# A change to a kernel

A Trainium2 kernel in raw Bass. Each change is traced through the code before it is run; then its result is given, and at the end why.

## The inputs

The reference program's inputs, by name, type and shape:

~~~text
x: float32 [64, 32, 128]
ctx_2048: float32 [64, 257, 256]
L0_xattn_w_qkv: float32 [384, 128]
L0_xattn_w_proj: float32 [128, 128]
L0_xattn_b_proj: float32 [128]
L0_attn_time_maa_x: float32 [1, 1, 128]
L0_attn_time_maa_w: float32 [1, 1, 128]
L0_attn_time_maa_k: float32 [1, 1, 128]
L0_attn_time_maa_v: float32 [1, 1, 128]
L0_attn_time_maa_r: float32 [1, 1, 128]
L0_attn_time_maa_g: float32 [1, 1, 128]
L0_attn_time_maa_w1: float32 [128, 160]
L0_attn_time_maa_w2: float32 [5, 32, 128]
L0_attn_time_decay: float32 [1, 1, 128]
L0_attn_time_decay_w1: float32 [128, 64]
L0_attn_time_decay_w2: float32 [64, 128]
L0_attn_time_faaaa: float32 [16, 8]
L0_attn_W_r: float32 [128, 128]
L0_attn_W_k: float32 [128, 128]
L0_attn_W_v: float32 [128, 128]
L0_attn_W_g: float32 [128, 128]
L0_attn_W_o: float32 [128, 128]
L0_attn_ln_w: float32 [128]
L0_attn_ln_b: float32 [128]
L0_ffn_gate_w: float32 [128, 8]
L0_ffn_Wg: float32 [8, 128, 352]
L0_ffn_Wu: float32 [8, 128, 352]
L0_ffn_Wd: float32 [8, 352, 128]
L0_ffn_Sg: float32 [128, 176]
L0_ffn_Su: float32 [128, 176]
L0_ffn_Sd: float32 [176, 128]
~~~

## The kernel

This version passes the check below. Parts that the changes do not touch are left out, as marked.

~~~python
from contextlib import ExitStack
import concourse.bass as bass
from concourse import mybir
F32 = mybir.dt.float32
F32R = mybir.dt.float32r
ALU = mybir.AluOpType
ACT = mybir.ActivationFunctionType
AX = mybir.AxisListType
BF16 = mybir.dt.bfloat16
I32 = mybir.dt.int32
P = 128
C = 128
# ... lines 13 to 15 left out
BLK = 512
NB = B * N // BLK
TPB = BLK // P
SPB = BLK // N
# ... lines 20 to 30 left out
E = 8
I = 352
# ... lines 33 to 37 left out
DROW = 384
# ... lines 39 to 44 left out
FFN_W_DMAS = 10
# ... lines 46 to 49 left out
def perceiver_layer(nc, t, out):
# ... lines 51 to 53 left out
    with ExitStack() as whole:
# ... lines 55 to 58 left out
        psum = whole.enter_context(nc.psum_tensor("psum", [P, 8, BLK], F32))
# ... lines 60 to 71 left out
        ident = sb("ident", [P, P])
# ... lines 73 to 84 left out
        w_gate = sb("w_gate", [P, E, I])
        w_up = sb("w_up", [P, E, I])
        w_down = sb("w_down", [P, E * DROW])
# ... lines 88 to 91 left out
        s_ffn_w_in = sem("s_ffn_w_in")
# ... lines 93 to 146 left out
        def ln_scalar_evacuate(act, which, banks, blocks):
            for n in blocks:
                act.wait_ge(s_ln_turned, NB * which + n + 1)
                nc.scalar.copy(ln_T[:, BLK * n:BLK * n + BLK], bank[banks[n % 2]][:]).then_inc(s_ln_T, 1)
# ... lines 151 to 156 left out
        def ln_tensor(pe, which, banks, blocks=range(NB)):
            for n in blocks:
                pe.wait_ge(s_ln_norm, NB * which + n + 1)
                if n >= 2:
                    pe.wait_ge(s_ln_T, NB * which + n - 1)
                for k in range(TPB):
                    last = pe.transpose(bank[banks[n % 2]][:, P * k:P * k + P], x_cen[:, TPB * n + k, :], ident[:])
                last.then_inc(s_ln_turned, 1)
        with ExitStack() as scope:
# ... lines 166 to 187 left out
            pT = sb("pT", [P, 2, 2, BLK], scope)
            pT_own = sb("pT_own", [P, 2, BLK], scope)
# ... lines 190 to 265 left out
            def _(sp):
# ... lines 267 to 305 left out
                def expert_weights(turn):
                    if turn == 1:
                        sp.dma_start(w_gate[:], t["L0_ffn_Wg"].rearrange("e h i -> h e i")).then_inc(s_ffn_w_in, 16)
                    elif turn == 2:
                        sp.dma_start(w_up[:], t["L0_ffn_Wu"].rearrange("e h i -> h e i")).then_inc(s_ffn_w_in, 16)
                    elif turn == 3:
                        for k, (start, size) in enumerate(expert_chunks(I)):
                            sp.dma_start(w_down[:].rearrange("p (e k c) -> p e k c", e=E, c=C)[0:size, :, k, :],
                                         t["L0_ffn_Wd"][:, start:start + size, :].rearrange("e i c -> i e c")).then_inc(s_ffn_w_in, 16)
                    else:
                        sp.dma_start(gate_w[:], t["L0_ffn_gate_w"]).then_inc(s_ffn_w_in, 16)
                        sp.dma_start(ws_gate[:], t["L0_ffn_Sg"]).then_inc(s_ffn_w_in, 16)
                        sp.dma_start(ws_up[:], t["L0_ffn_Su"]).then_inc(s_ffn_w_in, 16)
                        for k, (start, size) in enumerate(expert_chunks(IS)):
                            sp.dma_start(ws_down[0:size, k, :], t["L0_ffn_Sd"][start:start + size, :]).then_inc(s_ffn_w_in, 16)
# ... lines 321 to 335 left out
            def _(pool):
# ... lines 337 to 348 left out
                link(g.memset(ident[:], 0.0))
                g.affine_select(out=ident[:], in_=ident[:], compare_op=ALU.not_equal, fill=1.0, base=0,
# ... lines 351 to 427 left out
            def _(act):
                def projected(n):
                    act.wait_ge(s_proj, 3 * n + 1)
                    nc.scalar.copy(qT[:, BLK * n:BLK * n + BLK], bank[2][:]).then_inc(s_qT, 1)
# ... lines 432 to 491 left out
            def _(pe):
                pe.wait_ge(s_w_in, 64)
                pe.wait_ge(s_masks, 1)
                for k in range(4):
                    last = pe.transpose(bank[6][:, P * k:P * k + P], w_rows[:, k, :], ident[:])
                last.then_inc(s_w_turned, 1)
                pe.transpose(bank[7][:, 0:B], k_left[:], ident[0:B, 0:B]).then_inc(s_w_turned, 1)
                def project(n):
                    cols = slice(BLK * n, BLK * n + BLK)
# ... lines 501 to 504 left out
                    if n + 1 < NB:
                        ln_tensor(pe, 0, (0, 1), [n + 1])
# ... lines 507 to 512 left out
                    for k in range(TPB):
                        last = pe.matmul(bank[4 + n % 2][:, C * k:C * k + C], ln_T[:, BLK * n + P * k:BLK * n + P * k + P],
                                         w_T[:, 2, :], start=True, stop=True)
                    last.then_inc(s_proj, 1)
                ln_tensor(pe, 0, (0, 1), [0])
# ... lines 518 to 520 left out
                def keys(b, u):
# ... lines 522 to 526 left out
                    for c in range(KC):
                        last = pe.transpose(KEY_OUT[:, P * c:P * c + P], k_in[:, u, c, :], ident[:])
                    last.then_inc(s_keys, 1)
                def turn_probs(b, par, h):
                    for k in range(2):
                        for c in range(KC):
                            last = pe.transpose(bank[PT_BANK[h]][:, P * (2 * k + c):P * (2 * k + c) + P],
                                                probs_of(par, 2 * h + k)[:, P * c:P * c + P], ident[:])
                    return last
                def turn_own(b, par):
                    for gr in range(G):
                        last = pe.transpose(OWN_BANK[0:OWN_ROWS, P * gr:P * gr + P], probs_own(par, gr), ident[:])
# ... lines 539 to 602 left out
                for n in range(NB):
# ... lines 604 to 606 left out
                    for k in range(TPB):
                        last = pe.matmul(bank[n % 2][:, C * k:C * k + C], attn_T[:, BLK * n + P * k:BLK * n + P * k + P],
# ... lines 609 to 611 left out
            def _(v):
# ... lines 613 to 618 left out
                nc.vector.tensor_reduce(query_of[:], ident[:].rearrange("p (q n) -> p n q", n=N), AX.X, ALU.add)
                nc.vector.tensor_reduce(place_in_head[:], ident[:].rearrange("p (h d) -> p d h", h=H), AX.X, ALU.add)
# ... lines 621 to 656 left out
        w_split = {(name, part): whole.enter_context(nc.sbuf_tensor(f"{name}_{part}", shape, F32R))
# ... lines 658 to 661 left out
        def weight_parts(name, e):
            routed, shared = {"gate": (w_gate, ws_gate), "up": (w_up, ws_up)}[name]
# ... lines 664 to 669 left out
        with ExitStack() as scope:
# ... lines 671 to 676 left out
            value_high = scope.enter_context(nc.sbuf_tensor("value_high", [P, BLK], F32R))
            value_low = scope.enter_context(nc.sbuf_tensor("value_low", [P, BLK], F32R))
# ... lines 679 to 681 left out
            diff = tile("diff", [P, 2, BLK])
            mixed_x = tile("mixed_x", [P, BLK])
            mix_hidden = tile("mix_hidden", [P, BLK])
            small_hidden = tile("small_hidden", [TD + TM, BLK])
            decay_hidden, mix_hidden_last = small_hidden[0:TD, :], small_hidden[TD:TD + TM, :]
            mix_part = tile("mix_part", [P, 2, BLK])
            mixed = tile("mixed", [P, 2, 5, BLK])
            decay = tile("decay", [P, 2, BLK])
            recep = tile("recep", [P, 2, BLK])
            key = tile("key", [P, 2, BLK])
            gate = tile("gate", [P, 2, BLK])
            bonus_in = tile("bonus_in", [P, BLK])
            bonus = tile("bonus", [P, 2, BLK])
            kv = tile("kv", [P, 2, BLK])
            state = tile("state", [P, LAG + 1, BLK])
            read = tile("read", [P, LAG + 1, BLK])
# ... lines 698 to 714 left out
            PROD, Y, POST = (4, 5), bank[6], bank[7]
            SEQ, WITHIN = "p (s n) -> p s n", N
            def mixing(n):
                return [("hidden", n)] + [("mix", n, f) for f in range(5)]
# ... lines 719 to 755 left out
            def _(sp):
# ... lines 757 to 760 left out
            def _(pool):
# ... lines 762 to 772 left out
                g.tensor_tensor(centre[:], ident[:], same_head_mean[:], ALU.subtract)
# ... lines 774 to 776 left out
                for s in order:
                    n = s[1]
                    par = n % 2
                    if s[0] == "mix":
# ... lines 781 to 784 left out
                        g.tensor_tensor(mixed[:, par, f, :], mix_part[:, (5 * n + f) % 2, :],
                                        ln_T[:, BLK * n:BLK * n + BLK], ALU.add).then_inc(s_mixed, 1)
# ... lines 787 to 807 left out
                    elif s[0] == "gated":
                        pool.wait_ge(s_y_affine, n + 1)
                        pool.wait_ge(s_gate, n + 1)
                        if n:
                            pool.wait_ge(s_out, n)
                        g.tensor_tensor(y_gated[:], y_affine[:], gate[:, par], ALU.mult).then_inc(s_y_gated, 1)
            @block.scalar
            def _(act):
                ln_scalar_square(act, 1, range(NB - 1))
                ln_scalar_evacuate(act, 1, (0, 1), [0])
                ln_scalar_square(act, 1, [NB - 1])
                ln_scalar_evacuate(act, 1, (0, 1), range(1, NB))
                act.wait_ge(s_params_turned, 1)
                nc.scalar.copy(params[:], bank[2][:, 0:NPAR]).then_inc(s_params, 1)
                for s in order:
                    n = s[1]
                    par = n % 2
                    if s[0] == "hidden":
                        act.wait_ge(s_hidden, n + 1)
                        if n:
                            act.wait_ge(s_mix, 5 * n)
                        nc.scalar.activation(mix_hidden[:], HIDDEN[:], ACT.Tanh)
                        nc.scalar.activation(mix_hidden_last, HIDDEN_LAST[0:TM, :], ACT.Tanh).then_inc(s_hidden_out, 1)
                    elif s[0] == "project":
                        act.wait_ge(s_prod, prod_no[(s[2], n)] + 1)
                        source = prod_bank((s[2], n))
                        if s[2] == "decay1":
                            act.wait_ge(s_params, 1)
                            nc.scalar.activation(decay_hidden, source[0:TD, :], ACT.Tanh).then_inc(s_dhidden, 1)
                        elif s[2] == "r":
                            if n >= 2:
                                act.wait_ge(s_read, D * (n - 1))
                            nc.scalar.copy(recep[:, par], source).then_inc(s_recep, 1)
                        elif s[2] == "k":
                            if n >= 2:
                                act.wait_ge(s_kv, D * (n - 1))
                            nc.scalar.copy(key[:, par], source).then_inc(s_key, 1)
                        elif s[2] == "v":
                            if n:
                                act.wait_ge(s_bonus, n)
                                act.wait_ge(s_value_low, n)
                                act.wait_ge(s_prod, prod_no[("state", n - 1, D - 1)] + 1)
                            nc.scalar.copy(value_high[:], source)
                            nc.scalar.copy(value[:], source).then_inc(s_value, 1)
                        elif s[2] == "decay2":
                            nc.scalar.activation(decay_exp[:], source, ACT.Exp,
                                                 bias=params[:, PAR_DECAY:PAR_DECAY + 1]).then_inc(s_dexp, 1)
                            act.wait_ge(s_dexp, n + 1)
                            if n >= 2:
                                act.wait_ge(s_state, D * (n - 1))
                            nc.scalar.activation(decay[:, par], decay_exp[:], ACT.Exp, scale=-1.0).then_inc(s_decay, 1)
                        else:
                            if n >= 2:
                                act.wait_ge(s_y_gated, n - 1)
                            nc.scalar.activation(gate[:, par], source, ACT.Silu).then_inc(s_gate, 1)
                    elif s[0] == "state" and D * n + s[2] < len(splits):
                        act.wait_ge(s_ffn_w_in, 16 * FFN_W_DMAS)
                        exact, high, low = weight_parts(*splits[D * n + s[2]])
                        nc.scalar.copy(high, exact).then_inc(s_w_high, 1)
                    elif s[0] == "centre":
                        act.wait_ge(s_y, D * n + D)
                        if n:
                            act.wait_ge(s_y_norm, n)
                        nc.scalar.copy(y_cen[:], Y).then_inc(s_y_cen, 1)
                        if n:
                            act.wait_ge(s_var, n)
                        nc.scalar.activation(y_sq[:], Y, ACT.Square).then_inc(s_y_sq, 1)
                    elif s[0] == "variance":
                        act.wait_ge(s_var, n + 1)
                        act.wait_ge(s_read_zero, 1)
                        if n:
                            act.wait_ge(s_y_norm, n)
                        nc.scalar.activation(y_rstd[:], POST, ACT.Ln, bias=gn_eps[:]).then_inc(s_y_log, 1)
                        act.wait_ge(s_y_log, n + 1)
                        nc.scalar.activation(y_rstd[:], y_rstd[:], ACT.Exp, scale=-0.5).then_inc(s_y_rstd, 1)
                    elif s[0] == "norm":
                        act.wait_ge(s_y_norm, n + 1)
                        if n:
                            act.wait_ge(s_y_gated, n)
                        nc.scalar.activation(y_affine[:], y_norm[:], ACT.Identity, scale=params[:, PAR_LN_W:PAR_LN_W + 1],
# ... lines 888 to 896 stand in the diff
                            "k": (s_key, n + 1), "v": (s_value, n + 1), "g": (s_gate, n + 1),
                            "bonus": (s_bonus, n + 1), "state": (s_kv, D * n + key_[-1] + 1)}[key_[0]]
                by_no = {no: key_ for key_, no in prod_no.items()}
                def bank_free(key_):
                    no = prod_no[key_]
                    if no >= 2:
                        pe.wait_ge(*freed_by(by_no[no - 2]))
                def product(key_, lhsT, rhs, rows=P):
                    bank_free(key_)
                    pe.matmul(prod_bank(key_)[0:rows, :], lhsT, rhs, start=True, stop=True).then_inc(s_prod, 1)
# ... lines 907 to 912 stand in the diff
                            pe.wait_ge(s_ln_T, 2 * NB)
                            pe.wait_ge(s_params, 1)
                        else:
                            pe.wait_ge(s_hidden_out, n)
                        pe.matmul(HIDDEN, mix_w1[:, 0:4 * TM], mixed_x[:], start=True, stop=True)
                        pe.matmul(HIDDEN_LAST[0:TM, :], mix_w1[:, 4 * TM:5 * TM], mixed_x[:], start=True, stop=True).then_inc(s_hidden, 1)
                    elif s[0] == "mix":
                        f = s[2]
                        m = 5 * n + f
                        pe.wait_ge(s_hidden_out, n + 1)
                        if m >= 2:
                            pe.wait_ge(s_mix_out, m - 1)
                        rows = slice(TM * f, TM * f + TM)
                        w2, hid = (mix_w2[rows, :], mix_hidden[rows, :]) if f < 4 else (mix_w2_last, mix_hidden_last)
                        pe.matmul(bank[MIX[m % 2]], w2, hid, start=True, stop=True).then_inc(s_mix, 1)
                    elif s[0] == "project":
                        if s[2] == "decay1":
                            pe.wait_ge(s_mixed, 5 * n + 1)
                            product(("decay1", n), decay_w1[:], mixed[:, par, 0, :], TD)
                        elif s[2] == "decay2":
                            pe.wait_ge(s_dhidden, n + 1)
                            product(("decay2", n), decay_w2[:], decay_hidden)
                        else:
                            w, f = {"r": (W_R, 3), "k": (W_K, 1), "v": (W_V, 2), "g": (W_G, 4)}[s[2]]
                            pe.wait_ge(s_mixed, 5 * n + f + 1)
                            product((s[2], n), w_time[:, w, :], mixed[:, par, f, :])
                    elif s[0] == "bonus":
                        pe.wait_ge(s_bonus_in, n + 1)
                        product(s, same_head[:], bonus_in[:])
                    elif s[0] == "state":
                        pe.wait_ge(s_spread_value, 1)
                        pe.wait_ge(s_value_low, n + 1)
                        bank_free(s)
                        pe.matmul(prod_bank(s), spread_value[:, s[2], :], value_high[:], start=True, stop=False)
                        pe.matmul(prod_bank(s), spread_value[:, s[2], :], value_low[:], start=False, stop=True).then_inc(s_prod, 1)
                    elif s[0] == "y":
                        j = s[2]
                        q = D * n + j
                        pe.wait_ge(s_tocolumn, 1)
                        pe.wait_ge(s_read, q + 1)
                        if j == 0 and n:
                            pe.wait_ge(s_y_sq, n)
                        pe.matmul(Y, to_column[:, j, :], read[:, q % (LAG + 1)], start=(j == 0), stop=(j == D - 1)).then_inc(s_y, 1)
                    elif s[0] == "add_bonus":
                        pe.wait_ge(s_bonus, n + 1)
                        pe.matmul(Y, centre[:], bonus[:, par], start=False, stop=False)
                    elif s[0] == "variance":
                        pe.wait_ge(s_y_sq, n + 1)
                        if n:
                            pe.wait_ge(s_x2, n)
                        pe.matmul(POST, same_head_mean[:], y_sq[:], start=True, stop=True).then_inc(s_var, 1)
                    elif s[0] == "output":
                        pe.wait_ge(s_y_log, n + 1)
                        pe.wait_ge(s_y_gated, n + 1)
                        for k in range(TPB):
                            last = pe.matmul(POST[:, C * k:C * k + C], y_gated[:, P * k:P * k + P], w_time[:, W_O, :],
                                             start=True, stop=True)
                        last.then_inc(s_out, 1)
            @block.vector
            def _(v):
                ln_vector(v, 1)
                v.wait_ge(s_params, 1)
                for s in order:
                    n = s[1]
                    par = n % 2
                    cols = slice(BLK * n, BLK * n + BLK)
                    if s[0] == "shift":
                        v.wait_ge(s_ln_T, NB + n + 1)
                        x = ln_T[:, cols].rearrange(SEQ, n=N)
                        dx = diff[:, par].rearrange(SEQ, n=N)
                        if n >= 2:
                            v.wait_ge(s_mix_out, 5 * (n - 1))
                        nc.vector.tensor_tensor(dx[:, :, 1:N], x[:, :, 0:N - 1], x[:, :, 1:N], ALU.subtract)
                        nc.vector.tensor_scalar(dx[:, :, 0:1], x[:, :, 0:1], -1.0, None, ALU.mult).then_inc(s_diff, 1)
                        v.wait_ge(s_diff, n + 1)
                        if n:
                            v.wait_ge(s_hidden, n)
                        nc.vector.scalar_tensor_tensor(mixed_x[:], diff[:, par], params[:, PAR_X:PAR_X + 1],
                                                       ln_T[:, cols], ALU.mult, ALU.add).then_inc(s_mixed_x, 1)
                    elif s[0] == "mix":
# ... lines 993 to 1032 left out
                    elif s[0] == "output":
                        v.wait_ge(s_out, n + 1)
                        tiles = slice(TPB * n, TPB * n + TPB)
                        nc.vector.tensor_tensor(x_res[:, tiles, :], x_res[:, tiles, :],
                                                POST.rearrange("p (t c) -> p t c", c=C), ALU.add).then_inc(s_x2, 1)
# ... lines 1038 to 1040 left out
        with ExitStack() as scope:
# ... lines 1042 to 1083 left out
            sh_silu = tile("sh_silu", [P, 2, BLK])
            sh_up = tile("sh_up", [P, 2, BLK])
            sh_hidden = tile("sh_hidden", [P, 2, len(PIECES), BLK])
# ... lines 1087 to 1093 left out
            y_in = [w[:].rearrange("p e i -> p (e i)")[:, BLK * TOP * k:BLK * TOP * (k + 1)]
                    .rearrange("p (m t c) -> p m t c", m=TOP, t=TPB) for w in (w_gate, w_up) for k in range(2)]
            rest = 2 * TOP * BLK
            ex_hidden_T = w_gate[:].rearrange("p e i -> p (e i)")[:, rest:rest + 2 * DROW].rearrange("p (k i) -> p k i", k=2)
# ... lines 1098 to 1148 left out
            def _(sp):
# ... lines 1150 to 1168 left out
            def _(pool):
# ... lines 1170 to 1212 left out
            def _(act):
                def evacuate(n):
                    cols = slice(BLK * n, BLK * n + BLK)
# ... lines 1216 to 1270 left out
            def _(pe):
                pe.wait_ge(s_ffn_w_in, 16 * FFN_W_DMAS)
                pe.wait_ge(s_w_high, len(splits))
                pe.wait_ge(s_w_low, len(splits))
                def turn_rows(n):
# ... lines 1276 to 1278 left out
                    for k in range(TPB):
                        last = pe.transpose(bank[LN_BANK[n % 2]][:, P * k:P * k + P], rows_out[:, 0, TPB * n + k, 0:C], ident[:])
                    last.then_inc(s_ln_turned, 1)
                def logits(n):
                    pe.wait_ge(s_ln_T, 2 * NB + n + 1)
                    for k in range(TPB):
                        last = pe.matmul(LOGITS[n][:, k, :], ln_T[:, BLK * n + P * k:BLK * n + P * k + P], gate_w[:],
# ... lines 1286 to 1304 left out
                def shared_product(out, name, start, size, n):
                    _, high, low = weight_parts(name, E)
                    cols = slice(BLK * n, BLK * n + BLK)
# ... lines 1308 to 1349 left out
                def turn_slots(i):
# ... lines 1351 to 1357 left out
                    pe.transpose(bank[XT_BANK[i % 2]][:, 0:P], xs[:, i % NXS, 0:C], ident[:]).then_inc(s_xs_turned, 1)
# ... lines 1359 to 1371 left out
                def turn_hidden(i):
# ... lines 1373 to 1375 left out
                    for c, (start, size) in enumerate(DOWN):
                        last = pe.transpose(HT_BANK[0:size, P * c:P * c + P], ex_hidden[:, i % 2, start:start + size], ident[:])
                    last.then_inc(s_ex_turned, 1)
                def expert_down(i, col):
# ... lines 1380 to 1382 left out
                    for c, (start, size) in enumerate(DOWN):
                        last = pe.matmul(Y_BANK[:, 0:C], ex_hidden_T[0:size, i % 2, P * c:P * c + P],
                                         w_down[0:size, bass.ds(col + C * c, C)], start=(c == 0), stop=(c == len(DOWN) - 1))
# ... lines 1386 to 1401 left out
            def _(v):
# ... lines 1403 to 1474 left out
                def shared_low(n):
                    cols = slice(BLK * n, BLK * n + BLK)
# ... lines 1477 to 1562 left out
~~~

## The check

Each version is built for the chip and then run in the instruction-level simulator with its race detector on. The run must end, and the outputs must be finite and agree with the reference within bounds. A version can fail by a data race, a semaphore race, a deadlock, NaN or inf, wrong values, a read of memory that it has not written, or a refusal by the build. The simulator fills memory that was never written with NaN and refuses most reads of bytes that still belong to an earlier tile. The race detector takes semaphore waits and drains, with what follows from them, as order. Queue order serves between TensorE's matmuls and transposes, except in the row-tile case below; on another engine it does not order a compute instruction's write after an earlier compute instruction's read, whatever the distance. It also counts as data races, when nothing orders them, two engines on one PSUM bank and 32-partition quadrant, reads included; two matmuls from different row tiles of one tiling mode into one bank and quadrant; and two Pool instructions in which different Q7 cores both read or both write the same 16 partitions, the cores being counted from each operand's start partition. A wait on an engine's compute instruction covers its earlier compute instructions. Most reads of SBUF or PSUM bytes last written under another tensor's name are refused, padding included.

## Change 1, to the kernel above

~~~diff
--- before.py
+++ after.py
@@ -888,9 +888,17 @@
                                              bias=params[:, PAR_LN_B:PAR_LN_B + 1]).then_inc(s_y_affine, 1)
             @block.tensor
             def _(pe):
+                def keep_busy(count):
+                    for _ in range(count):
+                        pe.matmul(POST, ident[:], w_gate[:].rearrange("p e i -> p (e i)")[:, 0:BLK], start=True, stop=True)
                 pe.wait_ge(s_time_w_in, 16 * TIME_W_DMAS)
+                pe.wait_ge(s_ffn_w_in, 16 * FFN_W_DMAS)
                 pe.transpose(bank[2][:, 0:NPAR], param_rows[:], ident[0:NPAR, 0:NPAR]).then_inc(s_params_turned, 1)
-                ln_tensor(pe, 1, (0, 1))
+                keep_busy(8)
+                for n in range(NB):
+                    ln_tensor(pe, 1, (0, 1), [n])
+                    keep_busy(1)
+                keep_busy(1)
                 def freed_by(key_):
                     n = key_[1]
                     return {"decay1": (s_dhidden, n + 1), "decay2": (s_dexp, n + 1), "r": (s_recep, n + 1),
@@ -907,6 +915,8 @@
                 for s in order:
                     n = s[1]
                     par = n % 2
+                    if s == ("mix", 0, 0):
+                        keep_busy(1)
                     if s[0] == "hidden":
                         pe.wait_ge(s_mixed_x, n + 1)
                         if n == 0:
~~~

### Trace

1. Hunks, in order.
 - Hunk 1a adds `keep_busy(count)`: matmuls into POST (`bank[7]`), with `ident` stationary and the first 512 columns of `w_gate` moving, no increment.
 - Hunk 1b adds a PE wait on `s_ffn_w_in` for 160 before the `bank[2]` transpose.
 - Hunk 1c replaces one `ln_tensor(pe, 1, (0, 1))` by one call per block, with 8 dummies before, 1 after each block and 1 at the end.
 - Hunk 2 adds one dummy before `("mix", 0, 0)`.

2. Is the operand legal? `w_gate` is `[P, E, I]`, so flattened it has 8*352 = 2816 columns, and 0:512 lies inside. Both operands are F32 with 128 partitions. The output is 512 fp32 = 2048 bytes, exactly one bank, the limit the Trainium skill's PSUM page gives for a matmul. The same flattening is used for `y_in`. Legal.

3. Who writes these `w_gate` bytes before the first read? `sp.dma_start(w_gate[:], ...rearrange("e h i -> h e i"))` in the first block, with C = P = 128, fills every partition and column under the name `w_gate`. Its increment is one of those on `s_ffn_w_in`.
 DMA count: turn 1 gives 1, turn 2 gives 1, turn 3 gives 3 chunks of 352, and the last turn gives 3 plus the chunks of IS. Ten needs two IS chunks. The IS line is left out, but ACT in this same block and PE in the third block already wait for the same 160. If 160 is the full total, no partial count can satisfy it, so all data has landed.
 `ident` was built by Pool in the first block and PE already waited for `s_masks` and used it there.

4. Can the new wait hang? The ten DMAs are issued by SP in the first block, before this block's PE stream, so none needs a semaphore that PE raises here. ACT may wait for `s_params_turned`, and Vector for `s_params`, a little longer, but neither gates those DMAs. It closes.

5. Does splitting `ln_tensor` change its waits? For n = 0 and 1 it waits `s_ln_norm >= NB + n + 1` only. For n = 2 it also waits `s_ln_T >= NB + 1`, and at the last block n = NB-1 `s_ln_T >= 2*NB - 2`. The expressions use n itself, so each call gives what the full range gave. Banks n % 2 and the increments of `s_ln_turned` are unchanged. The dummies touch neither bank 0 nor bank 1, which ACT is reading.

6. Who else touches bank 7 while the dummies run? In this block POST is read by ACT at "variance" after `s_var >= n + 1` and by Vector at "output" after `s_out >= n + 1`. Both come from PE instructions issued after all dummies. By the tensor engine page of the Trainium skill, matmuls complete in program order, so those waits cover them.
 Could HIDDEN_LAST or MIX share bank 7? Their definitions are left out. Yet the "hidden" and "mix" matmuls carry no wait on `s_x2` or `s_y_log`, while POST is shared across engines under those, so sharing would already race in the passing code.

7. Could first-block readers of bank 7 still be active? There it received the `k_left` transpose and perhaps attention work; those lines are left out. The first instruction after the weight waits was already a transpose into `bank[2]`, with no wait on its first-block reader, ACT's `qT` copy or later use. Scoped SBUF tensors are also reallocated between the blocks. The first block's closing output matmuls need `attn_T`, which follows the evacuations. No printed line shows an open reader.

8. Do the PSUM bits suffer? Every dummy has `start=True`, which on trn2 clears only bank 7 bits. Y's accumulation stays in bank 6. The first real POST product, variance for n = 0, has `start=True, stop=True` and overwrites everything. No dummy lands inside a POST group, because the last runs before `("mix", 0, 0)`, well ahead of variance 0. The dummies all use 128 rows, so no row tile differs among them.

9. Is `w_gate` written while being read? In this block ACT's `nc.scalar.copy(high, exact)` only reads it, and its target is in `w_split`. The `y_in` aliasing starts in the third block. PE later increments `s_mix`, `s_prod` and `s_out`, which its consumers wait for, so the dummies are complete long before.

10. Does `s == ("mix", 0, 0)` match? `mixing` builds exactly such tuples; it matches once.

11. Weighing: no fault found. The riskiest access is the early write of bank 7, closed within the block by the `s_var` and `s_out` waits, and across the boundary resting on unprinted lines. The `w_gate` read is closed by the 160 wait. The forecast is a pass.

Verdict before the run: it passes the check (chance of passing: 91 in 100).

### Result

The version passed the check. It also gave the right result on a Trainium2 chip.

## Why change 1 passed

A near version read memory that it had not written, or went out of bounds:

~~~text
RuntimeError: Attempt to read data for sbuf tensor w_down (id: 32) accessed memory that's partially uninitialized
~~~

From that version to this one:

~~~diff
--- before.py
+++ after.py
@@ -891,5 +891,5 @@
                 def keep_busy(count):
                     for _ in range(count):
-                        pe.matmul(POST, ident[:], w_down[:, 0:BLK], start=True, stop=True)
+                        pe.matmul(POST, ident[:], w_gate[:].rearrange("p e i -> p (e i)")[:, 0:BLK], start=True, stop=True)
                 pe.wait_ge(s_time_w_in, 16 * TIME_W_DMAS)
                 pe.wait_ge(s_ffn_w_in, 16 * FFN_W_DMAS)
~~~

The riskiest place is the dummy's moving operand. The simulator fills unwritten memory with NaN and refuses a plain matmul's read of it, as the message shows. All 128 partitions of the 512 columns must therefore be written first.

`w_gate` is `[P, E, I]`, 8 * 352 = 2816 columns, and one load `sp.dma_start(w_gate[:], t["L0_ffn_Wg"]...)` covers the whole tensor. The wait `pe.wait_ge(s_ffn_w_in, 16 * FFN_W_DMAS)`, 160, puts all ten loads before the read.

The near version has the same wait but reads `w_down[:, 0:BLK]`. That tensor is loaded in pieces, into `[0:size, :, k, :]`. With I = 352 the sizes are likely 128, 128 and 96 (`expert_chunks` is not printed). Then partitions 96 to 127 of columns 256 to 383 have no printed writer, and 0:512 includes them. That fits "partially uninitialized"; the message does not name the bytes. The real use reads `w_down[0:size, ...]`, which keeps off the padding.

The output is also safe: the printed readers of `POST` wait for `s_var` or `s_out`, which later PE matmuls raise, and matmuls complete in program order by the Trainium skill's tensor engine page. `POST` and `Y` are different banks, so `start=True` leaves the accumulation in `Y` alone.

The trace in hindsight. Step 3 decided it: it found a load that covers all of `w_gate` and the 160 wait ahead of the read. Its count holds: 1 + 1 + 3 + 3 leaves 2 chunks of IS for ten.

Steps 3, 4, 6 and 7 rested partly on left-out lines: the IS chunks, the calls of `expert_weights`, the banks of `HIDDEN_LAST` and `MIX`, and the last first-block reader of bank 7. Step 8 also took the unprinted `order` to place the last dummy ahead of variance 0. The simulator's pass leaves no conflict found on bank 7 and no hang on the new wait; the chip run gave the right result.

To carry over. When a filler matmul reads an existing weight buffer, check that the loads cover every partition and column it names, chunk padding included, and that PE waits for the full count of those loads.
